# A change to a kernel

A Trainium2 kernel in raw Bass. Each change is traced through the code before it is run; then its result is given, and at the end why.

## The inputs

From the reference program:

~~~python
kernel_name = 'mk_seq_postln_d1_jaxref_r8_557d6e'
~~~

The reference program's inputs, by name, type and shape:

~~~text
L0_attn_x: float32 [8, 512, 128]
L0_attn_Wq: float32 [128, 128]
L0_attn_Wk: float32 [128, 64]
L0_attn_Wv: float32 [128, 64]
L0_attn_Wo: float32 [128, 128]
L0_attn_lambda_q1: float32 [4]
L0_attn_lambda_k1: float32 [4]
L0_attn_lambda_q2: float32 [4]
L0_attn_lambda_k2: float32 [4]
L0_attn_rms_w: float32 [8]
L0_ffn_router_w: float32 [128, 8]
L0_ffn_router_b: float32 [8]
L0_ffn_w1: float32 [8, 128, 1024]
L0_ffn_w2: float32 [8, 512, 128]
~~~

## The kernel

This version passes the check below. Parts that the changes do not touch are left out, as marked.

~~~python
import math
from contextlib import ExitStack
import numpy as np
import concourse.bass as bass
from concourse import mybir
F32 = mybir.dt.float32
BF16 = mybir.dt.bfloat16
U32 = mybir.dt.uint32
I32 = mybir.dt.int32
ALU = mybir.AluOpType
ACT = mybir.ActivationFunctionType
AX = mybir.AxisListType
B, T, E = 8, 512, 128
P = 128
H, KVH = 16, 8
HD = E // H // 2
NI = T // P
NX = 8
FFN = 512
NF = FFN // P
LAMBDA_INIT = 0.8 - 0.6 * math.exp(-0.3 * 12)
# ... lines 22 to 26 left out
TERMS = len(Q_PART)
L = 64
NB = T // L
MROW = 2 * TERMS * HD
VW = 2 * HD + 1
SUPER = KVH // 2
NS = B * SUPER
CH = [0, 8, 1, 7, 2, 6, 3, 5, 4]
NC = len(CH)
NU = 2 * NC
# ... lines 37 to 42 left out
SLOT = 256
NSLOT = B * T // SLOT + NX - 1
NTILE = B * T // P
# ... lines 46 to 53 left out
BATCH_USES = [(0, 0, "turn_attn", 8), (0, 4, "wo", 8), (0, 5, "q", -4), (0, 7, "q_swap", -4), (1, 0, "turn_x1", 9),
              (1, 4, "router", 9), (1, 5, "k", -3), (1, 7, "k_swap", -3), (3, 6, "v", -1)]
# ... lines 56 to 65 left out
                uses.append((name, b))
    return uses
ORDER = [use for g in range(PHASES) for t in range(NC) for use in bank_uses(g, t)]
INDEX = {use: n for n, use in enumerate(ORDER)}
# ... lines 70 to 76 stand in the diff
        def bank(name, width=512):
            return ctx.enter_context(nc.psum_tensor(name, [P, width], F32))
        def sem(name):
            return ctx.enter_context(nc.semaphore(name))
        qk_parts = nc.dram_tensor("qk_parts", (B, 2, TERMS, 2, 2, HD, KVH, T), BF16).ap()
        qk_apart = nc.dram_tensor("qk_apart", (B, 2, TERMS, 2, 2, HD, KVH, 2 * T), BF16).ap()
        max_rows = nc.dram_tensor("max_rows", (NS, 2, 2, NB, 3, 2, L), BF16).ap()
# ... lines 84 to 93 stand in the diff
        wq_s = sb("wq_s", [P, 4, P])
        wv_s = sb("wv_s", [P, KVH * 2 * HD])
        wo_s = sb("wo_s", [P, P])
        wo_n = sb("wo_n", [P, P])
        lam_s = sb("lam_s", [P, 4, HD])
        lam_p = sb("lam_p", [P, 2, HD])
        lam_d = sb("lam_d", [P, 4])
        lam_n = sb("lam_n", [P, 1])
        rms_s = sb("rms_s", [P, 1])
        rms_c = sb("rms_c", [P, 1])
        rw_s = sb("rw_s", [P, NX])
        rb_s = sb("rb_s", [P, NX])
        half = sb("half", [P, NI])
        xt_s = sb("xt_s", [P, NB, 2, L])
        rot1 = sb("rot1", [P, 2, T])
        rot2 = sb("rot2", [P, 2, T])
        rot = sb("rot", [P, 2, T])
        rest = sb("rest", [P, 2, T])
        parts = sb("parts", [P, 2, 3, T], BF16)
        apart = sb("apart", [P, 2, 3, NB, 2, L], BF16)
        v_aug = sb("v_aug", [P, 2, KVH, NB, 32])
        qd = sb("qd", [P, KVH, T], BF16)
        kd = sb("kd", [P, KVH, T], BF16)
        qz = sb("qz", [P, KVH, NB, 2, L], BF16)
        kz = sb("kz", [P, KVH, NB, 2, L], BF16)
        mr = sb("mr", [P, 2, NC, NB])
        mtmp = sb("mtmp", [P, 2, 2, NC, NB])
        mt = sb("mt", [P, 2, 2, 2, NB])
        mrest = sb("mrest", [P, 4 * NB])
        msplit = sb("msplit", [P, 4 * NB, 3], BF16)
        mturn = sb("mturn", [96, P], BF16)
        work = sb("work", [P, NU * T])
        prob = work[:, :].rearrange("p (i r t) -> p i r t", i=NC, r=2)
        ot = sb("ot", [P, T])
        on_s = sb("on_s", [P, NI, KVH, 2, 2 * VW])
        rl = sb("rl", [P, NI * KVH * 4])
        at = sb("at", [P, NI * KVH * 4, 2 * HD])
        dif = sb("dif", [P, NI * KVH * 2, 2 * HD])
        sq = sb("sq", [P, NI * KVH * 2, 2 * HD])
        ss = sb("ss", [P, NI * KVH * 2])
        nint = sb("nint", [P, NI * KVH * 2], I32)
        nv = sb("nv", [P, NI * KVH * 2])
        ny = sb("ny", [P, NI * KVH * 2])
        rinv = sb("rinv", [P, NI * KVH * 2])
        dn = sb("dn", [P, NI * KVH * 2, 2 * HD])
        dt_s = sb("dt_s", [P, T])
# ... lines 140 to 146 left out
        x1t = sb("x1t", [P, T])
        x1_all = sb("x1_all", [P, NTILE, XW])
        logit = sb("logit", [P, NTILE, NX])
        old = kz[:, :, :, :, :].rearrange("p k n j l -> p (k n j l)").bitcast(F32)
        RT, XS = NTILE * NX, RING * SLOT // P * XW
        rt = {n: old[:, RT * i:RT * i + RT].rearrange("p (n e) -> p n e", e=NX)
              for i, n in enumerate(("d", "e", "t", "oh", "a", "b", "c", "z"))}
# ... lines 154 to 174 left out
        bag2 = sb("bag2", [P, 2, SLOT // P, 2])
        var2 = sb("var2", [P, 2, SLOT // P])
        rstd2 = sb("rstd2", [P, 2, SLOT // P])
# ... lines 178 to 187 stand in the diff
        s_azero = sem("s_azero")
        s_vzero = sem("s_vzero")
        s_lam = sem("s_lam")
        s_lexp = sem("s_lexp")
        s_won = sem("s_won")
        s_first = sem("s_first")
        s_turned = [sem("s_turned_q"), sem("s_turned_k")]
        s_split = [sem("s_split_q"), sem("s_split_k")]
        s_part = [sem("s_part_q"), sem("s_part_k")]
        s_written = [sem("s_written_q"), sem("s_written_k")]
        s_apart = [sem("s_apart_q"), sem("s_apart_k")]
        s_stored = [sem("s_stored_q"), sem("s_stored_k")]
        s_vaug = sem("s_vaug")
        s_qz = [sem(f"s_qz{i}") for i in range(SUPER)]
# ... lines 202 to 249 left out
                body(RING * STEADY + n, STEADY, n)
        def wait(eng, s, n):
            if not isinstance(n, int) or n > 0:
# ... lines 253 to 262 stand in the diff
            for term, part in enumerate((Q_PART, K_PART)[a]):
                eng.dma_start(qk_parts[bn, a, term].rearrange("j r d k t -> (j r d k) t"),
                              parts[:, a, part, :]).then_inc(s_written[a], 16)
        def write_apart(eng, bn, a):
            wait(eng, s_apart[a], 2 * bn + 2)
            for term, part in enumerate((Q_PART, K_PART)[a]):
                eng.dma_start(qk_apart[bn, a, term].rearrange("j r d k t -> (j r d k) t"),
                              apart[:, a, part, :, :, :].rearrange("p n j l -> p (n j l)"))\
                    .then_inc(s_stored[a], 16)
        def load_dense(eng, dst, bn, a, q, done):
            for r in range(2):
                eng.dma_start(dst[L * r:L * r + MROW, 2 * q:2 * q + 2, :].rearrange("p k t -> p (k t)"),
                              qk_parts[bn, a, :, :, r, :, 2 * q:2 * q + 2, :]
                              .rearrange("m j d k t -> (m j) d (k t)")).then_inc(done, 16)
        def load_apart(eng, dst, bn, a, q, r, done):
            eng.dma_start(dst[L * r:L * r + MROW, 2 * q:2 * q + 2, :, :, :].rearrange("p k n j l -> p (k n j l)"),
                          qk_apart[bn, a, :, :, r, :, 2 * q:2 * q + 2, :]
# ... lines 280 to 290 stand in the diff
                wait(sp, s_free, INDEX["turn_max", s] + 1)
                sp.dma_start(max_rows[s].rearrange("v r q k j l -> (v r q k) (j l)"), mturn[:, :]).then_inc(s_mw, 16)
            def max_in(s):
                q = s % SUPER
                wait(sp, s_mw, 16 * (s + 1))
                for r in range(2):
                    for v in range(2):
                        sp.dma_start(qd[L * r + MROW:L * r + MROW + 6, 2 * q + v, :]
# ... lines 299 to 321 stand in the diff
                s = g + 1
                if s < NS:
                    b, q = s // SUPER, s % SUPER
                    wait(sp, s_nat, NU * (s - SUPER + 1))
                    if q == 0:
                        wait(sp, s_stored[0], STORED * (b + 1))
                        wait(sp, s_written[1], STORED * (b + 1))
                    for r in range(2):
                        load_apart(sp, qz, b, 0, q, r, s_qz[q])
                    load_dense(sp, kd, b, 1, q, s_qz[q])
                if g == 0:
                    sp.dma_start(x_sorted, c_pad).then_inc(s_xzero, 16)
                s = g - 1
                if 0 <= s < NS:
                    b, q = s // SUPER, s % SUPER
                    wait(sp, s_st, NU * (s - SUPER + 1))
                    if q == 0:
                        wait(sp, s_written[0], STORED * (b + 1))
                        wait(sp, s_stored[1], STORED * (b + 1))
                    load_dense(sp, qd, b, 0, q, s_kz[q])
                    max_out(s)
                    load_apart(sp, kz, b, 1, q, 0, s_kz[q])
                    max_in(s)
                    load_apart(sp, kz, b, 1, q, 1, s_kz[q])
                for a in range(2):
                    b = batch_at(g, a + 1, a + 1 - SUPER)
                    if b:
                        write_parts(sp, b, a)
                        write_apart(sp, b, a)
# ... lines 351 to 355 left out
                if b is not None and b + 1 < B:
                    wait(sp, s_free, INDEX["wo", b] + 1)
                    sp.dma_start(xn[:, :, :], x[(b + 1) * T:(b + 2) * T, :].rearrange("(i p) d -> p i d", p=P))\
# ... lines 359 to 367 left out
        def _(pe):
            def nat_wait(s, u):
                if u == 0:
                    wait(pe, s_qz[s % SUPER], LOADED * (s // SUPER + 1))
                wait(pe, s_max, NU * s + u - 2)
            def nat_mask(s, u):
                i, r = CH[u // 2], u % 2
                bk, lo = nat_b[(NU * s + u) % 3], L * r
                if 0 < i < NB:
                    pe.matmul(bk[:, :].rearrange("p (n t) -> p n t", t=L)[:, NB - 1 - i:NB:i, :],
                              ident_h[lo:lo + L, :], mask_h[lo:lo + L, :], start=True, stop=True)
                else:
                    pe.matmul(bk[:, T - L:T], ident_h[lo:lo + L, :], mask_h[lo:lo + L, 0:L], start=True, stop=True)
            def nat_a(s, u):
                i, r = CH[u // 2], u % 2
                bk, lo, kv, wa = nat_b[(NU * s + u) % 3], L * r, 2 * (s % SUPER), L * (NB - i)
                m = pe.matmul(bk[:, 0:wa], qz[lo:lo + L, kv, NB - 1 - i].rearrange("p j l -> p (j l)"),
                              kd[lo:lo + L, kv, 0:wa], start=False, stop=True, skip_group_check=True)
                if i == 0:
                    m.then_inc(s_nat, 1)
            def nat_b_(s, u):
                i, r = CH[u // 2], u % 2
                bk, lo, kv, wa = nat_b[(NU * s + u) % 3], L * r, 2 * (s % SUPER) + 1, L * (NB - i)
                pe.matmul(bk[:, wa:T], qz[lo:lo + L, kv, i - 1].rearrange("p j l -> p (j l)"),
                          kd[lo:lo + L, kv, 0:T - wa], start=False, stop=True, skip_group_check=True)\
                    .then_inc(s_nat, 1)
            def st_wait(s, u):
                q = s % SUPER
# ... lines 396 to 401 stand in the diff
                bk, lo = st_b[(NU * s + u) % 3], L * r
                if 0 < i < NB:
                    pe.matmul(bk[:, :].rearrange("p (n t) -> p n t", t=L)[:, 0:NB - i + 1:NB - i, :],
                              ident_h[lo:lo + L, :], turned_h[lo:lo + L, :], start=True, stop=True)
                else:
                    pe.matmul(bk[:, 0:L], ident_h[lo:lo + L, :], turned_h[lo:lo + L, 0:L], start=True, stop=True)
            def st_a(s, u):
                i, r = CH[u // 2], 1 - u % 2
                bk, lo, kv, wa = st_b[(NU * s + u) % 3], L * r, 2 * (s % SUPER), L * (NB - i)
                m = pe.matmul(bk[:, 0:wa], kz[lo:lo + L, kv, i].rearrange("p j l -> p (j l)"), qd[lo:lo + L, kv, L * i:T],
# ... lines 412 to 414 left out
            def st_b_(s, u):
                i, r = CH[u // 2], 1 - u % 2
                bk, lo, kv, wa = st_b[(NU * s + u) % 3], L * r, 2 * (s % SUPER) + 1, L * (NB - i)
                pe.matmul(bk[:, wa:T], kz[lo:lo + L, kv, NB - i].rearrange("p j l -> p (j l)"), qd[lo:lo + L, kv, wa:T],
                          start=False, stop=True, skip_group_check=True).then_inc(s_st, 1)
            def scores(g, u):
# ... lines 421 to 428 left out
                if has_nat and i < NB:
                    nat_a(g, u)
                if has_st and i < NB:
# ... lines 432 to 436 left out
            def pv(s, step):
                kv, vb = 2 * (s % SUPER), (s // SUPER) % 2
                at_once = list(range(2 * step, min(2 * step + 2, NC)))
# ... lines 440 to 443 left out
                blocks = [(v, pos, CH[pos] if v == 0 else NB - CH[pos]) for v in range(2) for pos in at_once]
                for v, pos, kb in sorted(blocks, key=lambda x: x[2]):
                    if kb == NB:
                        continue
                    for r in range(2):
                        t = 2 * v + r
                        cols = prob[:, pos, r, 0:T - L * kb] if v == 0 else prob[:, pos, r, L * kb:T]
                        m = pe.matmul(pv_b[32 * t:32 * t + 32, L * kb:T], v_aug[:, vb, kv + v, kb, :], cols,
                                      start=kb == 0, stop=True, skip_group_check=True)
                m.then_inc(s_pv, 1)
            def project(name, bk):
                k = ["q", "q_swap", "k", "k_swap"].index(name)
                return pe.matmul(bk[:, :], wq_s[:, k, :], xt_s[:, :, 0, :], start=True, stop=True)
            def project_v(bk):
                for n in range(NB):
                    m = pe.matmul(bk[:, L * n:L * n + L],
                                  xt_s[:, n, :, :].rearrange("p j l -> p (j l)"), wv_s[:, :], start=True, stop=True)
                return m
            def use(name, n):
                wait(pe, s_free, INDEX[name, n])
                if name == "turn_max":
                    wait(pe, s_msp, 4 * (n + 1))
# ... lines 466 to 471 stand in the diff
                elif name == "turn_attn":
                    wait(pe, s_post, 7 * n + 4)
                    for i in range(NI):
# ... lines 475 to 480 stand in the diff
                elif name == "turn_x1":
                    wait(pe, s_x1, 4 * n + 4)
                    for i in range(NI):
                        m = pe.transpose(misc[:, i * P:(i + 1) * P], x1_all[:, NI * n + i, 0:E], ident[:, :])
                elif name == "router":
                    for i in range(NI):
                        m = pe.matmul(misc[:, i * NX:(i + 1) * NX], x1t[:, i * P:(i + 1) * P], rw_s[:, :],
                                      start=True, stop=True)
                elif name == "v":
                    m = project_v(misc)
                else:
                    wait(pe, s_xt, 16 * (n + 1))
# ... lines 493 to 505 stand in the diff
            for g in range(PHASES):
                for t in range(NC):
                    for u in (2 * t, 2 * t + 1):
# ... lines 509 to 517 left out
            pe.matmul(banks[0][:, 0:NTILE * NX], tri[:, 0, :], oh, start=True, stop=True)
            pe.matmul(banks[1][:, 0:NTILE * NX], tri[:, 1, :], oh, start=True, stop=True).then_inc(s_rank, 1)
            def turn_x(j, k, n):
                wait(pe, s_xs[n], 16 * (k + 1))
                wait(pe, s_xst, j)
                for a in range(SLOT // P):
                    m = pe.transpose(banks[4][:, a * P:(a + 1) * P], xs[:, n, a, 0:E], ident[:, :])
                m.then_inc(s_xturn, 1)
            def hidden(j, k, n):
                wait(pe, s_xst, j + 1)
                wait(pe, s_wg[n], 16 * (k + 1))
                for f in range(NF):
                    wait(pe, s_u, NF * (j - 1) + f + 1)
                    for h in range(2):
                        m = pe.matmul(banks[f][:, h * SLOT:(h + 1) * SLOT],
# ... lines 533 to 535 left out
            def down(j, n):
                wait(pe, s_u, NF * (j + 1))
                wait(pe, s_ln, LN_STEPS * (j - 2) + 3)
                for a in range(SLOT // P):
                    for f in range(NF):
                        m = pe.matmul(banks[5 + n % 2][:, a * P:(a + 1) * P],
# ... lines 542 to 550 left out
                    down(j - 1, (n - 1) % RING)
            pe.wait_ge(s_pos, 1)
            turn_x(0, 0, 0)
            slots(pe, slot)
# ... lines 555 to 563 stand in the diff
                wait(act, s_pv, NPV * (s - 1) + pos // 2 + 1)
                nc.scalar.activation(prob[:, pos, r, :], st_b[(NU * s + u) % 3][:, :], ACT.Exp).then_inc(s_exp, 1)
            def take_v(src, bn):
                wait(act, s_pv, NPV * SUPER * (bn - 1))
                for j in range(2):
                    nc.scalar.activation(v_aug[L * j:L * j + L, bn % 2, :, :, VW * j:VW * j + 2 * HD],
                                         src[L * j:L * j + L, :].rearrange("p (n k v) -> p k n v", k=KVH, v=2 * HD),
                                         ACT.Copy).then_inc(s_vaug, 1)
            def take(name, n):
                if name in ("wo", "router", "q", "q_swap", "k", "k_swap"):
# ... lines 574 to 580 left out
                if name == "turn_max":
                    wait(act, s_mw, 16 * n)
                    dst, src = mturn[:, :], misc[0:96, 0:P // 2].bitcast(BF16)
                elif name == "turn_ot":
# ... lines 585 to 587 left out
                    dst = on_s[:, :, 2 * q:2 * q + 2, :, :].rearrange("p i k r c -> p i (k r) c")
                    src = misc[:, :].rearrange("p (i t c) -> p i t c", i=NI, t=4)[:, :, :, 0:2 * VW]
                elif name == "turn_attn":
                    dst, src = dt_s[:, :], misc[:, :]
                else:
                    dst, src = x1t[:, :], misc[:, :]
                nc.scalar.activation(dst, src, ACT.Copy).then_inc(s_free, 1)
            def take_ot(s):
                wait(act, s_pv, NPV * (s + 1))
                nc.scalar.activation(ot[:, :], pv_b[:, :], ACT.Copy).then_inc(s_ot, 1)
            def part(bn, a, k):
# ... lines 599 to 610 stand in the diff
                for t in range(NC):
                    if 0 <= g - LAG < NS:
                        exp(g - LAG, 2 * t)
# ... lines 614 to 618 left out
                    for a in range(2):
                        b = batch_at(g, a + 1, a + 1 - SUPER)
                        if b and t in (1, 3):
                            part(b, a, t // 2)
# ... lines 623 to 638 left out
            def slot(j, k, n):
                for f in range(NF):
                    wait(act, s_h, NF * j + f + 1)
                    wait(act, s_u, NF * (j - 1) + f + 1)
                    nc.scalar.activation(sa[:, f, :], banks[f][:, 0:SLOT], ACT.Silu).then_inc(s_silu, 1)
                if not isinstance(j, int) or j >= 2:
                    normalise(j - 2, k - (n < 2), (n - 2) % RING)
            slots(act, slot)
            for j in (NSLOT - 2, NSLOT - 1):
                normalise(j, j // RING, j % RING)
# ... lines 649 to 654 stand in the diff
                pool.memset(v_aug[L * j:L * j + L, :, :, :, VW * j + 2 * HD:VW * j + VW]
                            .rearrange("p b k n v -> p (b k n) v"), 1.0).then_inc(s_vzero, 1)
            def add(bn, a):
                wait(pool, s_turned[a], 2 * bn + 2)
                nc.gpsimd.tensor_tensor(rot[:, a, :], rot1[:, a, :], rot2[:, a, :], ALU.add).then_inc(s_split[a], 1)
            def rest_of(bn, a, k):
                wait(pool, s_part[a], 2 * bn + k + 1)
                wait(pool, s_split[a], 3 * bn + k + 1)
                if k == 0:
                    nc.gpsimd.tensor_tensor(rest[:, a, :], rot[:, a, :], parts[:, a, 0, :], ALU.subtract)\
                        .then_inc(s_split[a], 1)
                else:
                    wait(pool, s_written[a], STORED * bn)
                    nc.gpsimd.tensor_tensor(parts[:, a, 2, :], rest[:, a, :], parts[:, a, 1, :], ALU.subtract)\
                        .then_inc(s_split[a], 1)
            def split_max(s):
                src = mt[:, s % 2, :, :, :].rearrange("p v r q -> p (v r q)")
# ... lines 672 to 675 left out
                nc.gpsimd.tensor_copy(msplit[:, :, 0], src).then_inc(s_msp, 1)
                wait(pool, s_msp, n + 1)
                nc.gpsimd.tensor_tensor(mrest[:, :], src, msplit[:, :, 0], ALU.subtract).then_inc(s_msp, 1)
# ... lines 679 to 681 left out
                nc.gpsimd.tensor_tensor(msplit[:, :, 2], mrest[:, :], msplit[:, :, 1], ALU.subtract)\
                    .then_inc(s_msp, 1)
            NH = NI * KVH * 2
            def over_total(b):
                wait(pool, s_rl, 2 * b + 2)
                wait(pool, s_post, 7 * b)
                nc.gpsimd.tensor_tensor(at[:, :, :],
                                        on_s[:, :, :, :, :].rearrange("p i k r (j v) -> p (i k r j) v", v=VW)
                                        [:, :, 0:2 * HD],
                                        rl[:, :].unsqueeze(2).to_broadcast([P, 2 * NH, 2 * HD]), ALU.mult)\
                    .then_inc(s_post, 1)
            def difference(b):
                wait(pool, s_post, 7 * b + 1)
                pair = at[:, :, :].rearrange("p (n j) v -> p n j v", j=2)
                nc.gpsimd.tensor_tensor(dif[:, :, :], pair[:, :, 0, :], pair[:, :, 1, :], ALU.add).then_inc(s_post, 1)
            def square(b):
                wait(pool, s_post, 7 * b + 2)
                nc.gpsimd.tensor_tensor(sq[:, :, :], dif[:, :, :], dif[:, :, :], ALU.mult).then_inc(s_post, 1)
            def rms_norm(b):
                wait(pool, s_newton, NEWTON * (b + 1))
                wait(pool, s_post, 7 * b + 3)
                nc.gpsimd.tensor_tensor(dn[:, :, :], dif[:, :, :],
                                        rinv[:, :].unsqueeze(2).to_broadcast([P, NH, 2 * HD]), ALU.mult)\
                    .then_inc(s_post, 1)
            def layer_norm(b):
# ... lines 707 to 710 left out
                nc.gpsimd.tensor_scalar(vare[:, :], bag[:, :, 1], LN_EPS, None, ALU.add).then_inc(s_post, 1)
                wait(pool, s_post, n + 1)
                nc.gpsimd.tensor_tensor(rstd[:, :], vare[:, :], half[:, 0:NI], ALU.pow).then_inc(s_post, 1)
                wait(pool, s_post, n + 2)
                for i in range(NI):
                    m = nc.gpsimd.tensor_scalar(shift[:, i:i + 1], bag[:, i, 0:1], rstd[:, i:i + 1], -1.0, ALU.mult,
# ... lines 717 to 725 stand in the diff
                        split_max(g - 1)
                    for a in range(2):
                        b = batch_at(g, a, a - SUPER)
                        if b and t == 8:
                            add(b, a)
                        b = batch_at(g, a + 1, a + 1 - SUPER)
                        if b and t in (2, 4):
                            rest_of(b, a, t // 4)
# ... lines 734 to 768 left out
            for j in range(NSLOT):
# ... lines 770 to 774 left out
                for a in range(SLOT // P):
                    nc.gpsimd.tensor_scalar(shift2[:, par, a:a + 1], bag2[:, par, a, 0:1], rstd2[:, par, a:a + 1],
                                            -1.0, ALU.mult, ALU.mult).then_inc(s_rs2, 1)
# ... lines 778 to 781 left out
            scatter(NSLOT - 1)
        @block.vector
        def _(dve):
# ... lines 785 to 790 stand in the diff
                V.tensor_tensor((rot1, rot2)[k % 2][:, k // 2, :], src[:, :], rope[:, k, :], ALU.mult)\
                    .then_inc(s_turned[k // 2], 1)
                if done is not None:
                    wait(dve, s_turned[k // 2], 2 * bn + k % 2 + 1)
                    dve.nop(nofuse=True).then_inc(done, 1)
            def set_apart(bn, a):
                wait(dve, s_split[a], 3 * bn + 3)
                wait(dve, s_part[a], 2 * bn + 2)
                wait(dve, s_stored[a], STORED * bn)
                for j in range(2):
                    V.tensor_copy(apart[L * j:L * j + L, a, :, :, j, :].rearrange("p k n l -> p (k n) l"),
# ... lines 802 to 833 stand in the diff
                    wait(dve, s_ss, b + 1)
                wait(dve, s_newton, n)
                if k == 0:
                    m = V.tensor_scalar(nv[:, :], ss[:, :], 2 * HD * RMS_EPS, None, ALU.add)
                elif k == 1:
                    m = V.tensor_scalar(nint[:, :], nv[:, :].bitcast(I32), 1, None, ALU.logical_shift_right)
                elif k == 2:
                    m = V.tensor_scalar(rinv[:, :].bitcast(I32), nint[:, :], -1.0, float(0x5F3759DF), ALU.mult,
                                        ALU.add)
                elif k % 3 == 0:
                    m = V.scalar_tensor_tensor(ny[:, :], rinv[:, :], -0.5, rinv[:, :], ALU.mult, ALU.mult)
                elif k % 3 == 1:
                    m = V.tensor_tensor(ny[:, :], ny[:, :], nv[:, :], ALU.mult)
                else:
                    m = V.scalar_tensor_tensor(rinv[:, :], ny[:, :], 1.5, rinv[:, :], ALU.add, ALU.mult)
                m.then_inc(s_newton, 1)
            def row_max(s, u):
                wait(dve, s_nat, NU * s + u + 1)
                V.tensor_reduce(mr[:, u % 2, CH[u // 2], :],
                                nat_b[(NU * s + u) % 3][:, :].rearrange("p (n t) -> p n t", t=L), AX.X, ALU.max)\
                    .then_inc(s_max, 1)
            def pair_max(s):
                n = NC * NB
                wait(dve, s_max, NU * (s + 1))
                V.tensor_tensor(mtmp[:, :, :, :, :].rearrange("p v r i n -> p v (r i n)"),
                                mr[:, :, :, :].rearrange("p r i n -> p (r i n)").unsqueeze(1)
                                .to_broadcast([P, 2, 2 * n]),
                                seg[:, :, :, :, :].rearrange("p v r i n -> p v (r i n)"), ALU.add)\
# ... lines 862 to 864 left out
                V.tensor_reduce(mt[:, s % 2, 0, :, ::-1], mtmp[:, 0, :, 0:NB, :], AX.X, ALU.max).then_inc(s_mt, 1)
                V.tensor_reduce(mt[:, s % 2, 1, :, :], mtmp[:, 1, :, 1:NC, :], AX.X, ALU.max).then_inc(s_mt, 1)
            def take(name, n):
                if name not in ("q", "q_swap", "k", "k_swap", "wo", "router"):
# ... lines 869 to 871 left out
                if name == "wo":
                    wait(dve, s_xn, 16 * (n + 1))
                    wait(dve, s_x1, 4 * n)
                    V.tensor_tensor(res[:, :, :], misc[:, :].rearrange("p (i d) -> p i d", i=NI), xn[:, :, :],
                                    ALU.add).then_inc(s_free, 1)
# ... lines 877 to 883 left out
                elif name == "router":
                    V.tensor_tensor(logit[:, NI * n:NI * n + NI, :],
                                    misc[:, 0:NI * NX].rearrange("p (i e) -> p i e", i=NI),
                                    rb_s[:, :].unsqueeze(1).to_broadcast([P, NI, NX]), ALU.add)\
                        .then_inc(s_free, 1)
                else:
                    rotate(name, n, s_free, misc)
            for g in range(PHASES):
                for t in range(NC):
                    for u in (2 * t, 2 * t + 1):
# ... lines 894 to 898 left out
                        b = batch_at(g, 3, 7)
                        if b is not None and 1 <= u <= NEWTON:
                            inverse_root(b, u - 1)
# ... lines 902 to 907 stand in the diff
                        b = batch_at(g, a + 1, a + 1 - SUPER)
                        if b and t == 5:
                            set_apart(b, a)
                    b = batch_at(g, 2, 6)
                    if b is not None and t == 5:
                        wait(dve, s_free, INDEX["turn_ot", SUPER * b + SUPER - 1] + 1)
                        V.reciprocal(rl[:, :], on_s[:, :, :, :, :].rearrange("p i k r (j v) -> p (i k r j) v", v=VW)
                                     [:, :, 2 * HD]).then_inc(s_rl, 1)
                        wait(dve, s_rl, 2 * b + 1)
                        second = rl[:, :].rearrange("p (n j) -> p n j", j=2)[:, :, 1]
                        V.tensor_scalar(second, second, lam_n[:, 0:1], None, ALU.mult).then_inc(s_rl, 1)
# ... lines 919 to 924 left out
            io_k, io_j = iota[:, 0:16], iota[:, 16:16 + NSLOT]
            io_e, io_p = iota[:, 16 + NSLOT:16 + NSLOT + NX], iota[:, 16 + NSLOT + NX:17 + NSLOT + NX]
            io_t = iota[:, 17 + NSLOT + NX:]
            def over(a, shape, axis):
                return a.unsqueeze(axis).to_broadcast(shape)
            dve.wait_ge(s_free, len(ORDER))
            step(V.tensor_reduce(rmax[:, :], logit[:, :, :], AX.X, ALU.max))
            step(V.tensor_tensor(E_["d"][:, :, :], logit[:, :, :], over(rmax[:, :], D_, 2), ALU.subtract))
            step(V.tensor_tensor(E_["t"][:, :, :], logit[:, :, :], over(rmax[:, :], D_, 2), ALU.is_equal))
            step(V.scalar_tensor_tensor(E_["a"][:, :, :], E_["t"][:, :, :], -float(NX), over(io_e, D_, 1),
                                        ALU.mult, ALU.add))
            step(V.tensor_reduce(rmin[:, :], E_["a"][:, :, :], AX.X, ALU.min))
            dve.wait_ge(s_rexp, 1)
            step(V.tensor_reduce(rsum[:, :], E_["e"][:, :, :], AX.X, ALU.add))
# ... lines 939 to 943 left out
            step(V.tensor_copy(E_["b"][:, :, :], banks[1][:, 0:NTILE * NX].rearrange("p (n e) -> p n e", e=NX)))
            step(V.tensor_copy(E_["a"][:, :, :], E_["b"][:, :, :]))
            cur, nxt, d = "b", "c", 1
            while d < NTILE:
                step(V.tensor_copy(E_[nxt][:, 0:d, :], E_[cur][:, 0:d, :]))
                step(V.tensor_tensor(E_[nxt][:, d:, :], E_[cur][:, d:, :], E_[cur][:, 0:NTILE - d, :], ALU.add))
# ... lines 950 to 953 left out
            step(V.tensor_reduce(nsl[:, 0, :], cmp_n[:, :, :], AX.X, ALU.add))
            a = 0
            for d in (1, 2, 4):
                step(V.tensor_copy(nsl[:, a + 1, 0:d], nsl[:, a, 0:d]))
                step(V.tensor_tensor(nsl[:, a + 1, d:], nsl[:, a, d:], nsl[:, a, 0:NX - d], ALU.add))
# ... lines 959 to 973 left out
            def take_x(j, n):
                wait(dve, s_xturn, j + 1)
                wait(dve, s_h, NF * (j - 1))
                V.tensor_copy(xst[:, n % 2, :], banks[4][:, 0:SLOT]).then_inc(s_xst, 1)
            def mix(j, k, n):
# ... lines 979 to 996 left out
                V.tensor_scalar(var2[:, par], bag2[:, par, :, 1], LN_EPS, None, ALU.add).then_inc(s_ln, 1)
            def slot(j, k, n):
                for f in range(NF):
# ... lines 1000 to 1004 left out
                    V.tensor_tensor(u_s[:, n % 2, f, :], sa[:, f, :], banks[f][:, SLOT:2 * SLOT], ALU.mult)\
# ... lines 1006 to 1011 left out
def kernel(L0_attn_x, L0_attn_Wq, L0_attn_Wk, L0_attn_Wv, L0_attn_Wo, L0_attn_lambda_q1, L0_attn_lambda_k1,
           L0_attn_lambda_q2, L0_attn_lambda_k2, L0_attn_rms_w, L0_ffn_router_w, L0_ffn_router_b, L0_ffn_w1,
           L0_ffn_w2):
    import ml_dtypes
    import concourse.bacc as bacc
    from concourse.bass_utils import run_bass_kernel_spmd
    f = np.float32
    x = np.ascontiguousarray(L0_attn_x).reshape(B * T, E)
    j, r, d, kv = np.meshgrid(range(2), range(2), range(HD), range(KVH), indexing="ij")
    q_col = (((2 * kv + r) * 2 + j) * HD + d).ravel()
    q_swap = (((2 * kv + r) * 2 + j) * HD + (d ^ 2)).ravel()
    k_col = ((kv * 2 + j) * HD + d).ravel()
    k_swap = ((kv * 2 + j) * HD + (d ^ 2)).ravel()
    Wq, Wk, w2 = np.asarray(L0_attn_Wq), np.asarray(L0_attn_Wk), np.asarray(L0_ffn_w2)
    inv_freq = 1.0 / 10000.0 ** (np.arange(0, HD, 2, dtype=f) / HD)
    freqs = np.outer(np.arange(T, dtype=f), inv_freq)
    dd = d.ravel()
    cos = np.cos(freqs).astype(f).T[dd % 2]
    sin = np.sin(freqs).astype(f).T[dd % 2] * np.where(dd < 2, 1, -1)[:, None]
    scale = HD ** -0.5
    rope = np.stack([cos * scale, sin * scale, cos, sin], 1).astype(f)
    before = (np.arange(P)[:, None] < np.arange(P)[None, :]).astype(f)
    iota = np.concatenate([np.arange(16) * SLOT, np.arange(NSLOT), np.arange(NX)]).astype(f)
    rows = np.arange(B * T, dtype=f).reshape(NTILE, P).T
    iota = np.concatenate([np.broadcast_to(iota, (P, iota.size)), np.arange(P, dtype=f)[:, None], rows], 1)
    pad = np.zeros((NSLOT * SLOT, XW), f)
    pad[:, E + 1] = B * T + np.arange(NSLOT * SLOT)
    row = np.arange(P) % L
    apart = (row[:, None] == row[None, :]).astype(f)
# ... lines 1041 to 1050 stand in the diff
        "lam": np.concatenate([np.asarray(a) for a in (L0_attn_lambda_q1, L0_attn_lambda_k1, L0_attn_lambda_q2,
                                                       L0_attn_lambda_k2)]),
        "rms": np.tile(np.asarray(L0_attn_rms_w), H)[:, None],
        "router_w": np.asarray(L0_ffn_router_w), "router_b": np.asarray(L0_ffn_router_b),
# ... lines 1055 to 1063 stand in the diff
    nc = bacc.Bacc("TRN2", target_bir_lowering=False, num_devices=1)
    args = [nc.dram_tensor(k, v.shape, mybir.dt.from_np(v.dtype), kind="ExternalInput").ap()
            for k, v in arrays.items()]
    args.append(nc.dram_tensor("out_dram", (B * T + NSLOT * SLOT, E), F32, kind="ExternalOutput").ap())
    build(nc, *args)
    got = run_bass_kernel_spmd(nc, [arrays], core_ids=[0])
    return got.results[0]["out_dram"][0:B * T].reshape(B, T, E)
~~~

## The check

Each version is built for the chip and then run in the instruction-level simulator with its race detector on. The run must end, and the outputs must be finite and agree with the reference within bounds. A version can fail by a data race, a semaphore race, a deadlock, NaN or inf, wrong values, a read of memory that it has not written, or a refusal by the build. The simulator fills memory that was never written with NaN and refuses most reads of bytes that still belong to an earlier tile. The race detector takes semaphore waits and drains, with what follows from them, as order. Queue order serves between TensorE's matmuls and transposes, except in the row-tile case below; on another engine it does not order a compute instruction's write after an earlier compute instruction's read, whatever the distance. It also counts as data races, when nothing orders them, two engines on one PSUM bank and 32-partition quadrant, reads included; two matmuls from different row tiles of one tiling mode into one bank and quadrant; and two Pool instructions in which different Q7 cores both read or both write the same 16 partitions, the cores being counted from each operand's start partition. A wait on an engine's compute instruction covers its earlier compute instructions. Most reads of SBUF or PSUM bytes last written under another tensor's name are refused, padding included.

## Change 1, to the kernel above

~~~diff
--- before.py
+++ after.py
@@ -70,7 +70,7 @@
 def widths(i):
     return L * (NB - i), L * i
 def build(nc, xT, x, wq, wv, wo, lam, rms, router_w, router_b, w12, c_rope, c_ident, c_mask, c_seg, c_tri, c_iota,
-          c_spare, c_pad, out):
+          c_minus, c_pad, out):
     with ExitStack() as ctx:
         def sb(name, shape, dt=F32):
             return ctx.enter_context(nc.sbuf_tensor(name, shape, dt))
@@ -84,10 +84,8 @@
         x_sorted = nc.dram_tensor("x_sorted", (NSLOT * SLOT, XW), F32).ap()
         rope = sb("rope", [P, 4, T])
         ident = sb("ident", [P, P])
-        ident_b = sb("ident_b", [P, P], BF16)
-        ident_h = sb("ident_h", [P, P], BF16)
-        mask_h = sb("mask_h", [P, 2 * L], BF16)
-        turned_h = sb("turned_h", [P, 2 * L], BF16)
+        bits = sb("bits", [P, 4, P], BF16)
+        ident_b, ident_h, mask_h, turned_h = (bits[:, i, :] for i in range(4))
         seg = sb("seg", [P, 2, 2, NC, NB])
         tri = sb("tri", [P, 2, P])
         iota = sb("iota", [P, 16 + NSLOT + NX + 1 + NTILE])
@@ -178,10 +176,14 @@
         shift2 = sb("shift2", [P, 2, SLOT // P])
         banks = [bank(f"bank{i}") for i in range(8)]
         nat_b, st_b, pv_b, misc = banks[0:3], banks[3:6], banks[6], banks[7]
-        s_w = sem("s_w")
+        s_wq = sem("s_wq")
+        s_wk = sem("s_wk")
+        s_wv = sem("s_wv")
         s_rope = sem("s_rope")
         s_const = sem("s_const")
-        s_spare = sem("s_spare")
+        s_bits = sem("s_bits")
+        s_minus = sem("s_minus")
+        s_clear = sem("s_clear")
         s_xt = sem("s_xt")
         s_xn = sem("s_xn")
         s_half = sem("s_half")
@@ -253,10 +255,10 @@
                 eng.wait_ge(s, n)
         def before(g, t):
             return (g, t - 1) if t else (g - 1, NC - 1)
-        consts = [(ident[:, :], c_ident), (ident_b[:, :], c_mask[:, 0:P]), (wo_s[:, :], wo),
-                  (tri[:, :, :], c_tri), (iota[:, :], c_iota), (seg[:, :, :, :, :], c_seg),
-                  (lam_s[:, :, :].rearrange("p a d -> p (a d)"), lam.partition_broadcast(P)),
-                  (rw_s[:, :], router_w), (rms_s[:, :], rms), (rb_s[:, :], router_b.partition_broadcast(P))]
+        consts = [(ident[:, :], c_ident), (wo_s[:, :], wo), (seg[:, :, :, :, :], c_seg),
+                  (lam_s[:, :, :].rearrange("p a d -> p (a d)"), lam.partition_broadcast(P)), (rms_s[:, :], rms),
+                  (rw_s[:, :], router_w), (rb_s[:, :], router_b.partition_broadcast(P)),
+                  (tri[:, :, :], c_tri), (iota[:, :], c_iota)]
         ALL_CONST = 16 * len(consts)
         def write_parts(eng, bn, a):
             wait(eng, s_split[a], 3 * bn + 3)
@@ -280,11 +282,6 @@
                           .rearrange("m j d k t -> (m j) d (k t)")).then_inc(done, 16)
         STORED = 16 * TERMS
         LOADED = 16 * 4
-        spare = [(dst[L * r + MROW:L * r + L], n) for dst, n in ((qz[:, :, :, :, :].rearrange("p k n j l -> p (k n j l)"), 0),
-                                                                 (kd[:, :, :].rearrange("p k t -> p (k t)"), 0),
-                                                                 (kz[:, :, :, :, :].rearrange("p k n j l -> p (k n j l)"), 1),
-                                                                 (qd[:, :, :].rearrange("p k t -> p (k t)"), 0))
-                 for r in range(2)]
         @block.sync
         def _(sp):
             def max_out(s):
@@ -299,23 +296,21 @@
                                      .rearrange("p (q l) -> p q l", l=L),
                                      max_rows[s, v, r].rearrange("q k j l -> (k j) q l")).then_inc(s_mrow[q], 16)
             sp.dma_start(xt_s[:, :, :, :], xT[:, 0]).then_inc(s_xt, 16)
-            sp.dma_start(wq_s[:, :, :], wq).then_inc(s_w, 16)
-            sp.dma_start(wv_s[:, :], wv).then_inc(s_w, 16)
-            sp.dma_start(ident_h[:, :], c_mask[:, P:2 * P]).then_inc(s_w, 16)
-            sp.dma_start(mask_h[:, :], c_mask[:, 2 * P:3 * P]).then_inc(s_w, 16)
-            sp.dma_start(turned_h[:, :], c_mask[:, 3 * P:4 * P]).then_inc(s_w, 16)
+            sp.dma_start(wq_s[:, 2:4, :], wq[:, 2:4, :]).then_inc(s_wk, 16)
+            sp.dma_start(bits[:, :, :], c_mask).then_inc(s_bits, 16)
+            write_apart(sp, 0, 0)
+            wait(sp, s_stored[0], STORED)
+            for r in range(2):
+                load_apart(sp, qz, 0, 0, 0, r, s_qz[0])
+            write_parts(sp, 0, 0)
+            write_apart(sp, 0, 1)
+            sp.wait_ge(s_clear, 4)
+            for r in range(2):
+                sp.dma_start(kz[L * r + MROW:L * r + MROW + 6, :, :, :, :].rearrange("p k n j l -> p (k n j l)"),
+                             c_minus).then_inc(s_minus, 16)
             for dst, src in consts:
                 sp.dma_start(dst, src).then_inc(s_const, 16)
             sp.dma_start(xn[:, :, :], x[0:T, :].rearrange("(i p) d -> p i d", p=P)).then_inc(s_xn, 16)
-            write_apart(sp, 0, 0)
-            write_parts(sp, 0, 1)
-            write_parts(sp, 0, 0)
-            write_apart(sp, 0, 1)
-            wait(sp, s_stored[0], STORED)
-            for r in range(2):
-                load_apart(sp, qz, 0, 0, 0, r, s_qz[0])
-            wait(sp, s_written[1], STORED)
-            load_dense(sp, kd, 0, 1, 0, s_qz[0])
             wait(sp, s_first, 5)
             sp.dma_start(xt_s[:, :, :, :], xT[:, 1]).then_inc(s_xt, 16)
             for g in range(PHASES):
@@ -396,6 +391,7 @@
                 if u == 0:
                     wait(pe, s_kz[q], LOADED * (s // SUPER + 1))
                     wait(pe, s_mrow[q], LOADED * (s // SUPER + 1))
+                    wait(pe, s_minus, 32)
                 wait(pe, s_exp, NU * s + u - 2)
             def st_mask(s, u):
                 i, r = CH[u // 2], 1 - u % 2
@@ -466,6 +462,7 @@
                     m = pe.transpose(misc[0:96, 0:P // 2].bitcast(BF16),
                                      msplit[:, :, :].rearrange("p c k -> p (c k)"), ident_b[:, :])
                 elif name == "turn_ot":
+                    wait(pe, s_const, ALL_CONST)
                     wait(pe, s_ot, n + 1)
                     for i in range(NI):
                         m = pe.transpose(misc[:, i * P:(i + 1) * P], ot[:, i * P:(i + 1) * P], ident[:, :])
@@ -475,6 +472,7 @@
                         m = pe.transpose(misc[:, i * P:(i + 1) * P],
                                          dn[:, 16 * i:16 * i + 16, :].rearrange("p n v -> p (n v)"), ident[:, :])
                 elif name == "wo":
+                    wait(pe, s_won, 1)
                     for i in range(NI):
                         m = pe.matmul(misc[:, i * P:(i + 1) * P], dt_s[:, i * P:(i + 1) * P], wo_n[:, :],
                                       start=True, stop=True)
@@ -493,13 +491,15 @@
                     m = project(name, misc)
                 m.then_inc(s_misc, 1)
             pe.wait_ge(s_xt, 16)
-            pe.wait_ge(s_w, 80)
+            pe.wait_ge(s_wq, 16)
             for n, name in enumerate(["q", "q_swap", "k", "k_swap"]):
+                if n == 2:
+                    pe.wait_ge(s_wk, 16)
                 project(name, banks[n]).then_inc(s_first, 1)
+            pe.wait_ge(s_wv, 16)
             project_v(misc).then_inc(s_first, 1)
-            pe.wait_ge(s_const, ALL_CONST)
-            pe.wait_ge(s_spare, 16 * len(spare))
-            pe.wait_ge(s_won, 1)
+            pe.wait_ge(s_bits, 16)
+            pe.wait_ge(s_clear, 4)
             pe.wait_ge(s_vaug, 2)
             for a in range(2):
                 pe.wait_ge(s_turned[a], 2)
@@ -555,9 +555,9 @@
             down(NSLOT - 1, (NSLOT - 1) % RING)
         @block.scalar
         def _(act):
+            nc.scalar.dma_start(wq_s[:, 0:2, :], wq[:, 0:2, :]).then_inc(s_wq, 16)
             nc.scalar.dma_start(rope[:, :, :], c_rope).then_inc(s_rope, 16)
-            for dst, n in spare:
-                nc.scalar.dma_start(dst, c_spare[n, :, 0:dst.shape[1]]).then_inc(s_spare, 16)
+            nc.scalar.dma_start(wv_s[:, :], wv).then_inc(s_wv, 16)
             def exp(s, u):
                 pos, r = u // 2, 1 - u % 2
                 wait(act, s_st, NU * s + u + 1)
@@ -599,12 +599,16 @@
                 wait(act, s_split[a], 3 * bn + k + 1)
                 wait(act, s_written[a], STORED * bn)
                 nc.scalar.activation(parts[:, a, k, :], (rot, rest)[k][:, a, :], ACT.Copy).then_inc(s_part[a], 1)
+            for a in range(2):
+                part(0, a, 0)
+                part(0, a, 1)
+            act.wait_ge(s_split[1], 3)
+            write_parts(nc.scalar, 0, 1)
             act.wait_ge(s_first, 5)
             act.wait_ge(s_vzero, 3)
             take_v(misc, 0)
-            for a in range(2):
-                part(0, a, 0)
-                part(0, a, 1)
+            act.wait_ge(s_written[1], STORED)
+            load_dense(nc.scalar, kd, 0, 1, 0, s_qz[0])
             act.wait_ge(s_lam, 2)
             nc.scalar.activation(lam_d[:, 2:4], lam_d[:, 0:2], ACT.Exp).then_inc(s_lexp, 1)
             for g in range(PHASES):
@@ -649,6 +653,7 @@
         @block.gpsimd
         def _(pool):
             pool.memset(half[:, :], -0.5).then_inc(s_half, 1)
+            pool.memset(kd[:, :, :].rearrange("p k t -> p (k t)").bitcast(F32), 0.0).then_inc(s_clear, 1)
             pool.memset(v_aug[:, :, :, :, :].rearrange("p b k n v -> p (b k n v)"), 0.0).then_inc(s_vzero, 1)
             for j in range(2):
                 pool.wait_ge(s_vzero, j + 1)
@@ -717,9 +722,9 @@
                                                 ALU.mult)
                 m.then_inc(s_post, 1)
             pool.wait_ge(s_vzero, 3)
-            add(0, 1)
-            rest_of(0, 1, 0)
-            rest_of(0, 1, 1)
+            pool.memset(kz[:, :, :, :, :].rearrange("p k n j l -> p (k n j l)").bitcast(F32), 0.0).then_inc(s_clear, 1)
+            pool.memset(qd[:, :, :].rearrange("p k t -> p (k t)").bitcast(F32), 0.0).then_inc(s_clear, 1)
+            pool.wait_ge(s_clear, 4)
             for g in range(PHASES):
                 for t in range(NC):
                     if t == 0 and 0 <= g - 1 < NS:
@@ -785,6 +790,7 @@
             V = nc.vector
             V.memset(apart[:, :, :, :, :, :].rearrange("p a k n j l -> p (a k n j l)").bitcast(F32), 0.0)\
                 .then_inc(s_azero, 1)
+            V.memset(qz[:, :, :, :, :].rearrange("p k n j l -> p (k n j l)").bitcast(F32), 0.0).then_inc(s_clear, 1)
             def rotate(name, bn, done, src):
                 k = ["q", "q_swap", "k", "k_swap"].index(name)
                 wait(dve, s_split[k // 2], 3 * bn - 2)
@@ -802,32 +808,43 @@
                                   parts[L * j:L * j + L, a, :, :].rearrange("p k (n l) -> p (k n) l", l=L))\
                         .then_inc(s_apart[a], 1)
             dve.wait_ge(s_rope, 16)
-            for n, name in enumerate(["q", "q_swap", "k", "k_swap"]):
-                wait(dve, s_first, n + 1)
-                rotate(name, 0, None, banks[n])
-                if n == 1:
-                    wait(dve, s_turned[0], 2)
-                    V.tensor_tensor(rot[:, 0, :], rot1[:, 0, :], rot2[:, 0, :], ALU.add).then_inc(s_split[0], 1)
-            wait(dve, s_part[0], 1)
-            wait(dve, s_split[0], 1)
-            V.tensor_tensor(rest[:, 0, :], rot[:, 0, :], parts[:, 0, 0, :], ALU.subtract).then_inc(s_split[0], 1)
-            wait(dve, s_part[0], 2)
-            wait(dve, s_split[0], 2)
-            V.tensor_tensor(parts[:, 0, 2, :], rest[:, 0, :], parts[:, 0, 1, :], ALU.subtract).then_inc(s_split[0], 1)
+            def first_add(a):
+                wait(dve, s_turned[a], 2)
+                V.tensor_tensor(rot[:, a, :], rot1[:, a, :], rot2[:, a, :], ALU.add).then_inc(s_split[a], 1)
+            def first_rest(a, k):
+                wait(dve, s_part[a], k + 1)
+                wait(dve, s_split[a], k + 1)
+                src, dst = ((rot[:, a, :], rest[:, a, :]), (rest[:, a, :], parts[:, a, 2, :]))[k]
+                V.tensor_tensor(dst, src, parts[:, a, k, :], ALU.subtract).then_inc(s_split[a], 1)
+            wait(dve, s_first, 1)
+            rotate("q", 0, None, banks[0])
+            wait(dve, s_first, 2)
+            rotate("q_swap", 0, None, banks[1])
+            first_add(0)
+            wait(dve, s_first, 3)
+            rotate("k", 0, None, banks[2])
+            first_rest(0, 0)
+            wait(dve, s_first, 4)
+            rotate("k_swap", 0, None, banks[3])
+            first_rest(0, 1)
+            first_add(1)
             wait(dve, s_azero, 1)
             set_apart(0, 0)
+            first_rest(1, 0)
+            first_rest(1, 1)
             set_apart(0, 1)
-            dve.wait_ge(s_const, ALL_CONST)
-            V.tensor_tensor(lam_p[:, :, :], lam_s[:, 0:4:2, :], lam_s[:, 1:4:2, :], ALU.mult).then_inc(s_lam, 1)
-            dve.wait_ge(s_lam, 1)
-            V.tensor_reduce(lam_d[:, 0:2], lam_p[:, :, :], AX.X, ALU.add).then_inc(s_lam, 1)
-            dve.wait_ge(s_lexp, 1)
-            V.tensor_scalar(lam_n[:, :], lam_d[:, 3:4], lam_d[:, 2:3], -LAMBDA_INIT, ALU.subtract, ALU.add)\
-                .then_inc(s_lam, 1)
-            V.tensor_scalar(rms_c[:, :], rms_s[:, :], (1.0 - LAMBDA_INIT) * math.sqrt(2 * HD), None, ALU.mult)\
-                .then_inc(s_lam, 1)
-            dve.wait_ge(s_lam, 4)
-            V.tensor_scalar(wo_n[:, :], wo_s[:, :], rms_c[:, 0:1], None, ALU.mult).then_inc(s_won, 1)
+            def head_constants():
+                dve.wait_ge(s_const, ALL_CONST)
+                V.tensor_tensor(lam_p[:, :, :], lam_s[:, 0:4:2, :], lam_s[:, 1:4:2, :], ALU.mult).then_inc(s_lam, 1)
+                dve.wait_ge(s_lam, 1)
+                V.tensor_reduce(lam_d[:, 0:2], lam_p[:, :, :], AX.X, ALU.add).then_inc(s_lam, 1)
+                dve.wait_ge(s_lexp, 1)
+                V.tensor_scalar(lam_n[:, :], lam_d[:, 3:4], lam_d[:, 2:3], -LAMBDA_INIT, ALU.subtract, ALU.add)\
+                    .then_inc(s_lam, 1)
+                V.tensor_scalar(rms_c[:, :], rms_s[:, :], (1.0 - LAMBDA_INIT) * math.sqrt(2 * HD), None, ALU.mult)\
+                    .then_inc(s_lam, 1)
+                dve.wait_ge(s_lam, 4)
+                V.tensor_scalar(wo_n[:, :], wo_s[:, :], rms_c[:, 0:1], None, ALU.mult).then_inc(s_won, 1)
             def inverse_root(b, k):
                 n = NEWTON * b + k
                 if k == 0:
@@ -902,6 +919,8 @@
                         if b is not None and u == 0:
                             wait(dve, s_post, 7 * b + 3)
                             V.tensor_reduce(ss[:, :], sq[:, :, :], AX.X, ALU.add).then_inc(s_ss, 1)
+                    if g == 0 and t == NC - 1:
+                        head_constants()
                     if g < NS and t == NC - 1:
                         pair_max(g)
                     for a in range(2):
@@ -1041,10 +1060,9 @@
     causal = np.where(row[None, :] > row[:, None], MASKED, 0.0)
     own = np.arange(NB)[None, :] < NB - np.arange(NC)[:, None]
     seg = np.where(np.stack([own, ~own]), 0.0, -BIG).astype(f)[:, None].repeat(2, 1)
-    spare = np.zeros((2, L - MROW, KVH, NB, 2, L))
+    minus = np.zeros((3, 2, KVH, NB, 2, L))
     for j in range(2):
-        spare[1, j:6:2, :, :, j] = -1
-    spare = spare.reshape(2, L - MROW, KVH * NB * 2 * L)
+        minus[:, j, :, :, j] = -1
     arrays = {
         "xT": x.T.reshape(P, B, NB, 1, L).repeat(2, 3), "x": x, "wq": np.stack([Wq[:, q_col], Wq[:, q_swap], Wk[:, k_col], Wk[:, k_swap]], 1),
         "wv": np.asarray(L0_attn_Wv), "wo": np.asarray(L0_attn_Wo),
@@ -1055,9 +1073,9 @@
         "w12": np.concatenate([np.asarray(L0_ffn_w1), w2.reshape(NX, NF, P, E).transpose(0, 2, 1, 3)
                                .reshape(NX, P, NF * E)], 2).reshape(NX * P, 3 * FFN),
         "c_rope": rope, "c_ident": np.eye(P, dtype=f),
-        "c_mask": np.concatenate([np.eye(P), apart, causal, causal.T], 1).astype(ml_dtypes.bfloat16),
+        "c_mask": np.concatenate([np.eye(P), apart, causal, causal.T], 1).astype(ml_dtypes.bfloat16).reshape(P, 4, P),
         "c_seg": np.broadcast_to(seg, (P,) + seg.shape), "c_tri": np.stack([before, np.ones((P, P), f)], 1), "c_iota": iota,
-        "c_spare": spare.astype(ml_dtypes.bfloat16),
+        "c_minus": minus.reshape(6, KVH * NB * 2 * L).astype(ml_dtypes.bfloat16),
         "c_pad": pad,
     }
     arrays = {"in_" + k: np.ascontiguousarray(v) for k, v in arrays.items()}
~~~

### Trace

1. Hunks in order.
 - `build` argument `c_spare` becomes `c_minus`.
 - Four constant tensors become slices of `bits` [128, 4, 128] BF16.
 - `s_w` splits into `s_wq`, `s_wk`, `s_wv`, `s_bits`. `s_spare` becomes `s_minus` and `s_clear`.
 - `consts` drops `ident_b` and is reordered, leaving 9 entries.
 - The `spare` list goes.
 - SP prologue: reordered. The `write_parts(sp, 0, 1)`, `wait(sp, s_written[1], STORED)` and `load_dense(sp, kd, 0, 1, 0, ...)` lines go. `c_minus` loads into `kz` are added.
 - PE: waits on `s_minus`, `s_const`, `s_won` move into use sites. The prologue waits are split.
 - ACT: loads `wq` half and `wv`, runs `part` first, then `write_parts(nc.scalar, 0, 1)` and `load_dense(nc.scalar, kd, 0, 1, 0, ...)`.
 - Pool: memsets `kd`, `kz`, `qd`. Its batch-0 `add`/`rest_of` go.
 - DVE: memsets `qz`, takes over the K split, and moves the lambda work into `head_constants` at g=0, t=8.
 - Host: `minus` array and `c_mask` reshape.

2. `bits` and `c_mask`. The host concatenation is [128, 512], reshaped to (128, 4, 128). Slice 0 is eye, 1 `apart`, 2 `causal`, 3 its transpose, matching the unpack order. One DMA writes all of `bits`, and PE waits `s_bits` 16 before any mask matmul or `turn_max`. The two-dimensional slices keep dim 0 as the partition dimension, so the operands are legal.

3. `minus`. Its shape (3, 2, 8, 8, 2, 64) reshapes to 6 x 8192. Row 2c+j holds -1 where the inner j axis equals j, the same as the old `spare[1, j:6:2, :, :, j]`. The destination is rows L*r+MROW to +6 of `kz`, 8192 columns. The values agree.

4. Are the memsets ordered before the loads that overwrite them?
 - `qz`: the DVE memset precedes `set_apart(0, 0)` on DVE. SP's `write_apart(sp, 0, 0)` waits `s_apart[0]` at 2, and a wait on an engine's compute instruction covers its earlier compute ones. The following `load_apart` into `qz` is ordered.
 - `kd`: the Pool memset precedes the three `s_vzero` increments. ACT waits `s_vzero` 3 before its `load_dense`.
 - SP's `kz` minus loads, and every `kz`, `qd` or `kd` load in its loop, follow `sp.wait_ge(s_clear, 4)`. There are exactly 4 increments: three Pool, one DVE.
 - PE waits `s_clear` 4, so the rows above MROW are written before it reads 64-row operands.

5. Can the prologue deadlock?
 - DVE `first_add(0)` makes `s_split[0]`=1, ACT `part(0,0,0)` gives `s_part[0]`=1, and `first_rest(0,0)` gives split 2.
 - ACT `part(0,0,1)` gives part 2, and `first_rest(0,1)` gives split 3.
 - `first_add(1)` then makes `s_split[1]`=1, and ACT and DVE alternate to 3 likewise.
 - ACT next waits `s_first` 5. PE's five projections need only `s_xt`, `s_wq`, `s_wk`, `s_wv`, all issued without waits. No cycle shows.

6. Does `head_constants` close a cycle? ACT waits `s_lam` 2 before its phase loop. DVE reaches `head_constants` at g=0, t=8 after the `row_max` calls, which need PE's g=0 natural scores. The g=0 batch uses are `q` and `q_swap` for batch 1, taken by DVE. PE does not need ACT there beyond `s_vaug` 2, already given. DVE then waits `s_lexp`, which ACT gives once `s_lam` is 2. `pair_max` reads `seg` after the ALL_CONST wait in program order. `wo` waits `s_won` 1, and `turn_ot` waits `s_const`. Some g=0 lines are left out, but the printed ones show no cycle.

7. `s_qz[0]` counts: two SP loads and two ACT loads, 16 each, total 64 = LOADED. PE waits for the full 64, so a partial count cannot satisfy it.

8. Removed block, waits listed. The old SP prologue had `wait(sp, s_stored[0], STORED)`, which is kept, and `wait(sp, s_written[1], STORED)`, which is gone from SP. It now exists only as `act.wait_ge(s_written[1], STORED)` in front of ACT's own load. Which SP reads relied on it?

9. SP loop, g=0: `s = 1`, b=0, q=1. `wait(sp, s_nat, NU * (1 - 4 + 1))` has argument 18 * -2 = -36, so it emits nothing. `if q == 0` is false, so `wait(sp, s_written[1], ...)` is skipped. Then `load_dense(sp, kd, 0, 1, 1, s_qz[1])` reads `qk_parts[0, 1, :, :, r, :, 2:4, :]` from DRAM. Those bytes are written by ACT's `write_parts(nc.scalar, 0, 1)`, which increments `s_written[1]` on completion.

10. Does another SP wait carry that completion indirectly?
 - `s_apart[0]` 2, `s_apart[1]` 2 and `s_split[0]` 3 come from DVE. `set_apart(0, 1)` waits `s_split[1]` 3, `s_part[1]` 2 and `s_stored[1]` at 0, none following the DRAM write.
 - `s_stored[0]` counts SP's own `qk_apart` writes.
 - `s_clear` 4 is Pool and DVE memsets.
 - `s_first` 5 is PE projections.
 None depends on `s_written[1]`. SP never executed the write, and even on one queue the Trainium skill's DMA page says a DMA reading what an earlier one wrote needs its completion semaphore. The printed diff covers everything between the prologue and `s = g + 1`, so no hidden line intervenes.

11. Repeats: at g=1, s=2 loads `kd` q=2 first, with s_nat argument -18 and q nonzero, again before any `s_written[1]` wait. The first q==0 wait in this branch comes at g=3 (s=4), so nothing closes it in time.

12. Remaining: later `s_written[1]` increments come from SP for batch 1, after `part(1,1,·)` waits `s_written[1]` at STORED, so the mixed issuers do not overlap. Pool's `add(1, a)` overwrites `rot` after `s_turned[a]` 4, which covers DVE's reads and, through its `s_part` waits, ACT's.

13. Ranking: the only fault found is the unordered DRAM write (ACT queue) and read (SP queue) of `qk_parts[0, 1]`, present on every schedule as a missing edge. Numerically the write may land in time, since SP has several DMAs and waits between, but the detector should report a data race at SP's g=0 load of `kd`.

Verdict before the run: it fails with a data race (chance of passing: 5 in 100).

### Result

The version failed with a data race.

~~~text
RaceCondition: Single-core race (core 0)
READ(qk_parts) without proper synchronization with prior op WRITE(qk_parts) that updates s_written_k to 16, but this READ only waited on s_written_k >= 0. Both are SDMA packets (numbered per (queue, engine) ring, over the whole run, in the order their producers registered them): prior is packets on HWDGE queue of Activation (qActDynamicHW) engines 0,1,2,3,4,5,6,7,8,9,10,11,12,13,14,15 (#3 on engine 0); current is packets on HWDGE queue of SP (qSPDynamicHW) engines 0,1,2,3,4,5,6,7,8,9,10,11 (#38 on engine 0): different DMA queues, and nothing but a waited semaphore orders packets across queues. [cut]
Prior Instruction I-7839 : ACT DMACopy wait:S[s_split_k]>=3 out=[dt.bfloat16@qk_parts_set+393216:[[512, 128], [1, 512]]] in=[dt.bfloat16@parts_set+1536:[[3072, 128], [1, 512]]] queue=qActDynamicHW mode=Copy oob_is_err=True cce_op=AluOpType.bypass single_packet=False ant_dge_precooked=True  update:S[s_written_k]+=16
Current Instruction I-96 :  SP DMACopy out=[dt.bfloat16@kd_set+1024:[[4096, 48], [1, 1], [1, 1024]]] in=[dt.bfloat16@qk_parts_set+394240:[[32768, 12], [4096, 4], [1, 1024]]] queue=qSPDynamicHW mode=Copy oob_is_err=True cce_op=AluOpType.bypass single_packet=False ant_dge_precooked=False  update:S[s_qz1]+=16
~~~

## Trying a fix

Steps 9 to 11 already found it. The prior write is `write_parts(nc.scalar, 0, 1)`, which raises `s_written_k`; the current read is SP's `load_dense` into `kd` with `s_qz1`. The count `>= 0` is SP's missing wait, which one prologue wait supplies for `s_qz1` and the later quarters.

~~~diff
--- before.py
+++ after.py
@@ -312,4 +312,5 @@
                 sp.dma_start(dst, src).then_inc(s_const, 16)
             sp.dma_start(xn[:, :, :], x[0:T, :].rearrange("(i p) d -> p i d", p=P)).then_inc(s_xn, 16)
+            wait(sp, s_written[1], STORED)
             wait(sp, s_first, 5)
             sp.dma_start(xt_s[:, :, :, :], xT[:, 1]).then_inc(s_xt, 16)
~~~

SP now waits for all K-part writes of batch 0 before its loop, which orders every later `load_dense` into `kd`. ACT's writes need only `s_split[1]` 3, already implied by `s_apart[1]` 2, so no cycle arises. Batch 1 increments of `s_written[1]` come from SP after this wait and cannot disturb its count. The `s_clear`, `s_qz` and `s_split` counts trace clean; a fault hidden behind this one in left-out lines remains the main risk. Chance of passing: 85 in 100.

The patched version passed the check.

The run confirms that the wait closes the reported race, and the check reports no second fault; the patched version was not run on a chip. It cures the fault. SP's loads for the next batch's `xt_s` and for s=1's `qz` now also stand behind ACT's K writes. Directly ahead of g=0's `load_dense` would also do. The forecast's "orders every later" holds for batch 0; later batches rely on the `if q == 0:` wait.

## Why change 1 failed

The deciding rule, as the message puts it, is that nothing but a waited semaphore orders packets across DMA queues, here SP's read after ACT's write of the same bytes; the Trainium skill's DMA page likewise asks for a wait on the first DMA's completion semaphore before a DMA that reads what it wrote. Before the change, `wait(sp, s_written[1], STORED)` stood in SP's prologue ahead of the loop, so all later SP loads of batch 0's K parts followed it in program order. The change left that wait to ACT alone, so a chip could load stale K data into `kd`; not run.

The trace in hindsight. The verdict before the run was right. Steps 9 and 10 decided it and hold. Step 11's "nothing closes it in time" for g=1 rests on left-out SP lines at the end of the g=0 trip, and the message names only the g=0 read. Its claim does not reach g=2: by then SP has passed `max_out(0)`, whose `s_free` wait follows PE's full `s_qz[0]` wait, and so ACT's wait on `s_written[1]`; part of that chain is in left-out lines. Step 6 leans on the left-out body of `bank_uses`. Its "PE does not need ACT there beyond `s_vaug` 2" is false, since the full `s_qz[0]` of step 7 includes ACT's two loads; ACT issues them before it waits on `s_lam`, so they close no cycle. The patched version passed with `head_constants` unchanged and one wait added to the new prologue, which settles the doubts of steps 4 to 7 and 12 for the simulator only.

To carry over. When a DRAM write and its first read move to another issuing engine, list every later read left on the old engine and find a wait ahead of it that follows the write's completion, directly or through other waits, working out guards such as `if q == 0:` and counts that are zero or negative in the first trips.
